# A change to a kernel

A Trainium2 kernel in raw Bass. Each change is traced through the code before it is run; then its result is given, and at the end why.

## The inputs

From the reference program:

~~~python
kernel_name = 'mk_seq_postln_d1_jaxref_r8_83b021'
~~~

The reference program's inputs, by name, type and shape:

~~~text
L0_attn_embeddings: float32 [8, 512, 128]
L0_attn_W_Q: float32 [128, 128]
L0_attn_W_K: float32 [128, 128]
L0_attn_W_V: float32 [128, 128]
L0_ffn_gate_w: float32 [128, 8]
L0_ffn_gate_b: float32 [8]
L0_ffn_w1: float32 [8, 128, 512]
L0_ffn_b1: float32 [8, 512]
L0_ffn_w2: float32 [8, 512, 128]
L0_ffn_b2: float32 [8, 128]
L0_ffn_ln_g: float32 [128]
L0_ffn_ln_b: float32 [128]
~~~

## The kernel

This version passes the check below. Parts that the changes do not touch are left out, as marked.

~~~python
from contextlib import ExitStack
import concourse.bass as bass
from concourse import mybir
F32 = mybir.dt.float32
F16 = mybir.dt.float16
BF16 = mybir.dt.bfloat16
I32 = mybir.dt.int32
U32 = mybir.dt.uint32
U8 = mybir.dt.uint8
ALU = mybir.AluOpType
ACT = mybir.ActivationFunctionType
AX = mybir.AxisListType
P = 128
FIRST = 4
UNROLL = 8
LAG = 4
W1_LAG = 3
AHEAD = 3
W1_AHEAD = 2
# ... lines 20 to 24 left out
def moe_block(nc, emb, W_Q, W_K, W_V, gate_w, gate_b, w1, b1, w2, b2, ln_g, ln_b, out):
    B, S, D = emb.shape
    E, _, F = w1.shape
# ... lines 28 to 35 left out
    NP = len(PARTS)
    REGION = N + P
    SLOTS = REGION * E + (E - 1) * P
    J = N * TOPK // P + E - 1
# ... lines 40 to 42 left out
    BODIES = -(-J // UNROLL)
    LAST = J - (BODIES - 1) * UNROLL
# ... lines 45 to 47 left out
    ROW = D + 2
    GATE, BACK = D, D + 1
    slots = nc.dram_tensor("slots", [SLOTS, ROW], F32, kind="Internal").ap()
    returned = nc.dram_tensor("returned", [TOPK * N + BLOCKS * P, D], F32, kind="Internal").ap()
    ctx = ExitStack()
    with ctx:
# ... lines 54 to 57 left out
        ident = sb("ident", [P, P])
        ident_b = sb("ident_b", [P, P], BF16)
        mask = sb("mask", [P, P], BF16)
        before = sb("before", [P, P], F16)
        ones_h = sb("ones_h", [P, P], F16)
        ones = sb("ones", [P, NP * E])
        eps = sb("eps", [P, 1])
        unused = sb("unused", [P, 1])
# ... lines 66 to 98 left out
        both = sb("both", [P, 2, TB + 1, E], F16)
# ... lines 100 to 118 left out
        expert_of = sb("expert_of", [1, LAG + J + 2], I32)
# ... lines 120 to 122 left out
        w2_all = sb("w2_all", [P, E * FC * D])
# ... lines 124 to 127 left out
        bias_f = sb("bias_f", [LO + E, D])
        bias_t = sb("bias_t", [LO + E, D], F16)
        bias = sb("bias", [P, D], F16)
        RING = 4
        w1_now = sb("w1_now", [P, UNROLL, F])
        slot_x = sb("slot_x", [P, UNROLL, ROW])
        slot_back = sb("slot_back", [P, J], U32)
        slot_gate = sb("slot_gate", [P, 2 * UNROLL])
        slot_xT = sb("slot_xT", [P, RING, P])
        h = sb("h", [P, RING, F])
# ... lines 138 to 140 left out
        pair = sb("pair", [P, TOPK, NT, D])
# ... lines 142 to 145 left out
        bank = [ctx.enter_context(nc.psum_tensor(f"bank{i}", [P, 512], F32)) for i in range(8)]
        A0, A1, S01, S2, S3, T0, T1, O = bank
        score = [S01[:, 0:P], S01[:, P:3 * P], S2[:, 0:3 * P], S3[:, 0:4 * P]]
        ps_of_step = (O, A0, T0, T1)
# ... lines 150 to 155 stand in the diff
        const_ready = sem("const_ready")
        ones_ready = sem("ones_ready")
        w_loaded = sem("w_loaded")
# ... lines 159 to 161 left out
        ew_loaded = sem("ew_loaded")
# ... lines 163 to 166 left out
        v_psum, v_ready = sem("v_psum"), sem("v_ready")
        scores_psum, negmax_ready = sem("scores_psum"), sem("negmax_ready")
        probs_ready = sem("probs_ready")
        pT_psum, pT_ready = sem("pT_psum"), sem("pT_ready")
        attn_psum, attn_read = sem("attn_psum"), sem("attn_read")
# ... lines 172 to 177 left out
        dispatch_ready, numbers_ready = sem("dispatch_ready"), sem("numbers_ready")
# ... lines 179 to 182 left out
        bias_loaded, bias_ready = sem("bias_loaded"), sem("bias_ready")
# ... lines 184 to 189 left out
        first_psum, step_done = sem("first_psum"), sem("step_done")
        slotT_ready, h_ready, y_ready = sem("slotT_ready"), sem("h_ready"), sem("y_ready")
# ... lines 192 to 197 left out
        NCONST, FIRST_CONST = 13 + B, 4
        UNITS = 3
        UNIT = [(0, 1), (2,), (3,)]
        block = ctx.enter_context(nc.Block())
        def xn(t):
            return rows[:, 0, t, 0:D]
# ... lines 204 to 214 left out
        def _(sp):
# ... lines 216 to 218 left out
            def copy_rows(b):
                tiles = slice(b * TB, (b + 1) * TB)
                sp.wait_ge(xn_ready, b + 1)
                sp.dma_start(rows[:, 1, tiles, 0:D], rows[:, 0, tiles, 0:D]).then_inc(rows_copied[b], 16)
            def fill_pads(e, at):
                sp.dma_start(slots[bass.ds(at, P), :], empty[:, e, :]).then_inc(padded_out, 16)
            def pad_rows():
                sp.wait_ge(pads_known, 1)
                _, at = nc.values_load_multi_w_load_instructions(
                    pad_at[0:1, :], engines=[mybir.EngineType.SP], min_val=0, max_val=SLOTS - P,
                    skip_runtime_bounds_check_because="a region has room for a tile behind its last row")
                return at
            def tile_rows(first, n):
                _, at = nc.values_load_multi_w_load_instructions(
                    row_of[0:1, bass.ds(first, n)], engines=[mybir.EngineType.SP], min_val=0, max_val=SLOTS - P,
                    skip_runtime_bounds_check_because="table_link() computes a tile's first row")
                return at
            def tile_experts(first, n):
                _, e = nc.values_load_multi_w_load_instructions(
                    expert_of[0:1, bass.ds(LAG + first, n)], engines=[mybir.EngineType.SP], min_val=0, max_val=E - 1,
                    skip_runtime_bounds_check_because="table_link() computes 0 .. E - 1")
                return e
            def load_w1(j, e):
                sp.wait_ge(step_done, j - UNROLL + 1)
                sp.dma_start(w1_now[:, j % UNROLL, :], w1[bass.ds(e, 1)].rearrange("a p f -> (a p) f")).then_inc(w1_loaded[j % UNROLL], 16)
            def load_slots(s, at):
                sp.dma_start(slot_x[:, s, :], slots[bass.ds(at, P), :]).then_inc(slot_loaded[s], 16)
# ... lines 246 to 249 left out
            def wait_whole(n):
                for r, done in enumerate(returns_to(WHOLE[n])):
# ... lines 252 to 265 left out
            for row, src in ((lng, ln_g), (lnb, ln_b)):
                sp.dma_start(row[:], src.rearrange("(a e) -> a e", a=1).broadcast_to([P, D])).then_inc(small_loaded, 16)
            for e in range(E):
                sp.dma_start(w1_all[:, e, :], w1[e]).then_inc(ew_loaded, 16)
                sp.dma_start(w2_all[:, e * FC * D:(e + 1) * FC * D].rearrange("p (c d) -> p c d", c=FC),
# ... lines 271 to 282 stand in the diff
                    sp.wait_ge(pT_ready, B * UNITS)
                elif s == AHEAD + 3:
                    copy_rows(B - 2)
                load_slots(s, at)
            def body(i):
                tiles = LAST if isinstance(i, int) and i == BODIES - 1 else UNROLL
                at = tile_rows(i * UNROLL, tiles)
                late = isinstance(i, int) and i >= BOUND
                pads = pad_rows() if i == PADS_IN else []
                first_w1 = max(i * UNROLL - W1_LAG, BOUND * UNROLL) if late else 0
                experts = tile_experts(first_w1, i * UNROLL + tiles - W1_LAG - first_w1) if late else []
                for s in range(tiles):
                    j = i * UNROLL + s
                    sp.wait_ge(slot_read, j - (UNROLL - 1))
                    sp.sem_inc(wait_held, 1)
                    if isinstance(i, int) and j == FULL:
                        sp.wait_ge(dispatched[1], 16 * TOPK * (B - FIRST) * TB)
                        sp.wait_ge(padded_out, 16 * E)
                        sp.wait_ge(emptied, 16)
                    load_slots(s, at[s])
                    if i == PADS_IN:
                        fill_pads(s, pads[s])
                    if j == UNROLL + AHEAD - 1:
                        copy_rows(B - 1)
                    if late and j - W1_LAG >= BOUND * UNROLL:
                        load_w1(j - W1_LAG, experts[j - W1_LAG - first_w1])
                    for b, at_j in LOAD_AT.items():
                        if isinstance(i, int) and j == at_j:
                            if b in (0, FIRST):
                                wait_whole(0 if b < FIRST else 1)
                            load_pair(b)
            for i in range(1, BOUND):
                body(i)
            sp.wait_ge(numbers_ready, 2)
            for i in range(BOUND, BODIES):
                body(i)
            for k, e in enumerate(tile_experts(J - W1_LAG, W1_LAG)):
# ... lines 320 to 332 left out
        def _(pe):
            def transpose_x(b):
                pe.wait_ge(x_loaded[b], 16)
                if b:
                    pe.wait_ge(v_ready, b)
                for t in range(TB):
                    m = nc.tensor.transpose(A0[:, t * P:(t + 1) * P], x[:, b * TB + t, :], ident[:])
                m.then_inc(xT_psum, 1)
            def project_g(b):
                pe.wait_ge(xT_ready, b + 1)
                nc.tensor.matmul(A0[:], mqk[:], xT[:], start=True, stop=True).then_inc(g_psum, 1)
            def project_v(b):
                pe.wait_ge(g_ready, b + 1)
                for t in range(TB):
                    m = nc.tensor.matmul(A0[:, t * P:(t + 1) * P], xT[:, t * P:(t + 1) * P], wv[:], start=True, stop=True)
                m.then_inc(v_psum, 1)
            def scores(b):
                pe.wait_ge(g_ready, b + 1)
                if b:
                    pe.wait_ge(probs_ready, b * UNITS)
                for u in range(UNITS):
                    for i in UNIT[u]:
                        nc.tensor.matmul(score[i], gT[:, i * P:(i + 1) * P], xT[:, 0:(i + 1) * P], start=True, stop=False)
                        m = nc.tensor.matmul(score[i][:, i * P:(i + 1) * P], ident_b[:], mask[:], start=False, stop=True)
                    m.then_inc(scores_psum, 1)
            def transpose_probs(b, u):
                bk = (T0, T1, T0)[u]
                pe.wait_ge(probs_ready, b * UNITS + (u + 1))
                if u == 2:
                    pe.wait_ge(pT_ready, b * UNITS + 1)
                elif u == 0 and b:
                    pe.wait_ge(pT_ready, b * UNITS)
                o0 = OFF[UNIT[u][0]]
                for i in UNIT[u]:
                    for j in range(i + 1):
                        o = OFF[i] + j * P
                        m = nc.tensor.transpose(bk[:, o - o0:o - o0 + P], probs[:, o:o + P], ident[:])
                m.then_inc(pT_psum, 1)
            def weigh_values(b, u):
                pe.wait_ge(pT_ready, b * UNITS + (u + 1))
                if u == 0:
                    pe.wait_ge(v_ready, b + 1)
                    if b:
                        pe.wait_ge(attn_read, b)
                for i in UNIT[u]:
                    for j in range(i + 1):
                        o = OFF[i] + j * P
                        m = nc.tensor.matmul(O[:, i * P:(i + 1) * P], probsT[:, o:o + P], v[:, j, :],
                                             start=(j == 0), stop=(j == i))
                if u == UNITS - 1:
                    m.then_inc(attn_psum, 1)
            def transpose_xn(b):
                pe.wait_ge(xn_ready, b + 1)
                if b:
                    pe.wait_ge(logits_read, b)
                    pe.wait_ge(route_read, b)
                else:
                    pe.wait_ge(b1_ready, 1)
                for t in range(TB):
                    m = nc.tensor.transpose(A1[:, t * P:(t + 1) * P], xn(b * TB + t), ident[:])
                m.then_inc(xnT_psum, 1)
            def gate(b):
                pe.wait_ge(xnT_ready, b + 1)
                if b == 0:
                    pe.wait_ge(gate_loaded, 32)
                for t in range(TB):
                    m = nc.tensor.matmul(A1[:, t * E:(t + 1) * E], xnT[:, t * P:(t + 1) * P], gw[:], start=True, stop=True)
                m.then_inc(logits_psum, 1)
            def prefix_sums(b):
                pe.wait_ge(both_ready, b + 1)
                where = prefix_psum
                nc.tensor.matmul(where, before[:], both[:, b % 2, :, :].rearrange("p t e -> p (t e)"), start=True, stop=False)
                for t in range(TB):
                    m = nc.tensor.matmul(where[:, (t + 1) * E:].rearrange("p (t e) -> p t e", e=E), ones_h[:],
                                         both[:, b % 2, t:t + 1, :].broadcast_to([P, TB - t, E]),
                                         start=False, stop=(t == TB - 1))
                m.then_inc(route_psum, 1)
            def transpose_slots(i, s):
# ... lines 411 to 445 stand in the diff
            nc.tensor.transpose(A1[:, P:2 * P], wk[:], ident[:]).then_inc(wT_psum, 1)
            transpose_x(0)
            pe.wait_ge(wT_ready, 1)
            nc.tensor.matmul(A1[:, 2 * P:3 * P], wqkT[:, 0:P], wqkT[:, P:2 * P], start=True, stop=True).then_inc(m_psum, 1)
            pe.wait_ge(m_ready, 1)
            project_g(0)
            project_v(0)
# ... lines 453 to 465 stand in the diff
                pe.wait_ge(slotT_ready, i * UNROLL + (s + 1))
                if late:
                    pe.wait_ge(w1_loaded[s], (i - BOUND) * 16 + 16)
                else:
                    pe.wait_ge(w1_ready, i * UNROLL + (s + 1))
                first = isinstance(i, int) and i == 0
                if not first or s > 2:
                    pe.wait_ge(h_ready, i * UNROLL + (s - 2))
                bank_ = psH_first[s] if first else psH[s % 4]
                for c in range(FC):
                    o, cols = bank_[:, c * P:(c + 1) * P], slice(c * P, (c + 1) * P)
                    m = nc.tensor.matmul(o, w1_now[:, s, cols], slot_xT[:, s % RING, :], start=True, stop=True)
                m.then_inc(step_done, 1)
            def contract(j, s, e):
                pe.wait_ge(h_ready, j + 1)
                if not isinstance(j, int) or j > 3:
# ... lines 482 to 484 left out
                for c in range(FC):
                    w2_c = w2_all[:].bitcast(U8)[:, 4 * c * D:][:, bass.ds(e[0], 4 * D)].bitcast(F32)
                    m = nc.tensor.matmul(o, h[:, s % RING, c * P:(c + 1) * P], w2_c, start=False, stop=(c == FC - 1))
                return m
            def expert_numbers(first, n):
                _, e = nc.values_load_multi_w_load_instructions(expert_of[0:1, bass.ds(first, n)],
# ... lines 491 to 500 stand in the diff
                        transpose_slots(i + 1, s + AHEAD - UNROLL)
                    if not first or s >= LAG:
                        contract(i * UNROLL + s - LAG, (s - LAG) % UNROLL, e[s])
# ... lines 504 to 517 stand in the diff
            pe.wait_ge(numbers_ready, 2)
            with pe.Fori(BOUND, BODIES - 1) as i:
                body(i, late=True)
            body(BODIES - 1, late=True, last=True)
            e = expert_numbers(J, LAG)
            for s in range(LAG):
                contract(J - LAG + s, (J - LAG + s) % UNROLL, e[s]).then_inc(step_done, 1)
        @block.scalar
        def _(act):
            def copy_g(b):
                act.wait_ge(g_psum, b + 1)
                nc.scalar.activation(gT[:], A0[:], ACT.Copy).then_inc(g_ready, 1)
            def copy_v(b):
                act.wait_ge(v_psum, b + 1)
                nc.scalar.activation(v[:].rearrange("p t d -> p (t d)"), A0[:], ACT.Copy).then_inc(v_ready, 1)
            def copy_xnT(b):
                act.wait_ge(xnT_psum, b + 1)
                nc.scalar.activation(xnT[:], A1[:], ACT.Copy).then_inc(xnT_ready, 1)
            def copy_probsT(b, u):
                act.wait_ge(pT_psum, b * UNITS + (u + 1))
                a, n = OFF[UNIT[u][0]], OFF[UNIT[u][-1] + 1] - OFF[UNIT[u][0]]
                nc.scalar.activation(probsT[:, a:a + n], (T0, T1, T0)[u][:, 0:n], ACT.Copy).then_inc(pT_ready, 1)
            def normalise_x(b):
                act.wait_ge(rstd_ready, b + 1)
                for t in range(TB):
                    m = nc.scalar.activation(xn(b * TB + t), z[:, t, :], ACT.Identity, bias=shift[:, t:t + 1], scale=rstd[:, t:t + 1])
                m.then_inc(xn_ready, 1)
            def exponentials(b):
                for u in range(UNITS):
                    act.wait_ge(negmax_ready, b * UNITS + (u + 1))
                    for i in UNIT[u]:
                        col = slice(b * TB + i, b * TB + i + 1)
                        m = nc.scalar.activation(probs[:, OFF[i]:OFF[i + 1]], score[i], ACT.Exp,
                                                 bias=negmax[:, col], accum_out=rowsum[:, col])
                    m.then_inc(probs_ready, 1)
            def copy_xT(b):
                act.wait_ge(xT_psum, b + 1)
                nc.scalar.activation(xT[:], A0[:], ACT.Copy).then_inc(xT_ready, 1)
            def gate_tanh(b):
                tiles = slice(b * TB, (b + 1) * TB)
# ... lines 558 to 582 stand in the diff
            nc.scalar.activation(wqkT[:], A1[:, 0:2 * P], ACT.Copy).then_inc(wT_ready, 1)
            act.wait_ge(m_psum, 1)
            nc.scalar.activation(mqk[:], A1[:, 2 * P:3 * P], ACT.Copy, scale=SCALE).then_inc(m_ready, 1)
            copy_xT(0)
# ... lines 587 to 593 stand in the diff
                                                                engines=[mybir.EngineType.Activation], min_val=0, max_val=E - 1,
                                                                skip_runtime_bounds_check_because="table_link() computes 0 .. E - 1")
                return e
            def take_w1(s, e):
                nc.scalar.activation(w1_now[:, s % UNROLL, :], w1_all[:, bass.ds(e, 1), :].rearrange("p a f -> p (a f)"),
                                     ACT.Copy).then_inc(w1_ready, 1)
            def gelu(j, s, first):
                act.wait_ge(step_done, j + 1)
                bank_ = psH_first[s] if isinstance(j, int) and j < UNROLL else psH[s % 4]
                for c in range(FC):
                    cols = slice(c * P, (c + 1) * P)
                    m = nc.scalar.activation(h[:, s % RING, cols], bank_[:, cols], ACT.Gelu,
                                             bias=b1_cols[:, c:][:, bass.ds(first, 1)])
# ... lines 607 to 613 left out
            def take_root(r):
                act.wait_ge(aggregated, r + 1)
                tiles = root_tiles(r)
                nc.scalar.activation(sum_var[:, tiles].rearrange("p (t a) -> p t a", a=1), sum_moments[:, tiles, 1:2],
                                     ACT.Sqrt, bias=eps[:]).then_inc(rooted, 1)
            def normalise_late(b, r, done, n=TB):
                act.wait_ge(scaled, r + 1)
# ... lines 621 to 640 stand in the diff
                        if j in ROOT_AT:
                            take_root(ROOT_AT.index(j))
                        if j in (NORM_AT, OUT_AT):
                            act.wait_ge(scaled, 1 if j == NORM_AT else 2)
                        t = NORM_FROM + 2 * (j - NORM_AT)
                        if NORM_FROM <= t < EARLY:
                            normalise(t, normed)
                        if j >= OUT_AT:
                            normalise(2 * (j - OUT_AT), res_ready)
# ... lines 650 to 660 stand in the diff
                if i == BOUND:
                    act.wait_ge(numbers_ready, 2)
                body(i, last=(i == BODIES - 1))
# ... lines 664 to 675 left out
        def _(dve):
            vec = nc.vector
            def maxima(b, u):
                dve.wait_ge(scores_psum, b * UNITS + (u + 1))
# ... lines 680 to 682 left out
            def residual(b):
# ... lines 684 to 691 left out
                m.then_inc(attn_read, 1)
            def rsqrt_step(i, r, variance, tmp):
                if i == 0:
                    vec.tensor_scalar(r.bitcast(I32), variance.bitcast(I32), -0.5, RSQRT_MAGIC, ALU.mult, ALU.add)
                elif i in (1, 5):
                    vec.tensor_tensor(tmp, r, r, ALU.mult)
                elif i == 2:
                    vec.tensor_tensor(tmp, tmp, variance, ALU.mult)
                elif i == 3:
                    vec.scalar_tensor_tensor(out=tmp, in0=tmp, scalar=-10.0 / 3.0, in1=tmp, op0=ALU.add, op1=ALU.mult)
                elif i == 4:
                    vec.scalar_tensor_tensor(out=r, in0=tmp, scalar=5.0, in1=r, op0=ALU.add, op1=ALU.mult)
                elif i == 6:
                    vec.scalar_tensor_tensor(out=tmp, in0=tmp, scalar=-0.5 * 0.375 ** 3, in1=variance, op0=ALU.mult, op1=ALU.mult)
                else:
                    vec.scalar_tensor_tensor(out=r, in0=tmp, scalar=1.5 * 0.375, in1=r, op0=ALU.add, op1=ALU.mult)
            def add_ln_b(b):
                x1 = rows[:, 0, b * TB:(b + 1) * TB, 0:D]
# ... lines 710 to 722 stand in the diff
                    dve.wait_ge(attn_read, b + 1)
                    for t in range(TB):
                        vec.bn_stats(stats[:, t, :], z[:, t, :])
                if route is not None:
                    route_link(route, 0)
                if choose:
# ... lines 729 to 732 left out
                if table:
                    first_table(0)
                if norm:
                    for t in range(TB):
                        vec.bn_aggr(moments[:, t, :], stats[:, t, :])
                if route is not None:
                    route_link(route, 1)
                if choose:
# ... lines 741 to 743 left out
                if table:
                    first_table(1)
                if norm:
                    vec.tensor_scalar(var[:].rearrange("p (t a) -> p t a", a=1), moments[:, :, 1:2], EPS, None, ALU.add)
                if route is not None:
                    route_link(route, 2)
                if choose:
# ... lines 751 to 755 left out
                if table:
                    first_table(2)
                if norm:
                    rsqrt_step(0, rstd[:], var[:], square[:])
                if choose:
# ... lines 761 to 764 left out
                if route is not None:
                    route_link(route, 3)
                if norm:
                    dve.drain()
                    rsqrt_step(1, rstd[:], var[:], square[:])
                if choose:
                    if not norm:
                        dve.drain()
                    vec.tensor_tensor(both[:, buf, 0:TB, :], chosen[:, buf, 0, :, :], chosen[:, buf, 1, :, :], ALU.add).then_inc(both_ready, 1)
                if norm:
                    for i in range(2, 8):
                        dve.drain()
# ... lines 777 to 782 stand in the diff
            ROUTE_LINKS = 4
            def route_link(b, q):
                tiles, buf = slice(b * TB, (b + 1) * TB), b % 2
# ... lines 786 to 792 left out
                elif q == 1:
# ... lines 794 to 798 left out
                elif q == 2:
                    vec.tensor_reduce(slot_f[:], picked_place[:].rearrange("p k (t e) -> p (k t) e", e=E), AX.X, ALU.add)
                    dve.wait_ge(egap_ready, b + 1)
                    vec.tensor_scalar(rows[:, 0, tiles, GATE], egap[:, tiles], -0.5, 0.5, ALU.mult, ALU.add)
                else:
                    vec.tensor_copy(slot_of[:, b, :], slot_f[:])
                    vec.tensor_scalar(rows[:, 1, tiles, GATE], egap[:, tiles], 0.5, 0.5, ALU.mult, ALU.add).then_inc(dispatch_ready, 1)
# ... lines 806 to 810 left out
            def split_found(first, n):
                vec.tensor_scalar(row_of[:, first:first + n], found[:, 0:n], 0xFFFF, None, ALU.bitwise_and)
                vec.tensor_scalar(expert_of[:, LAG + first:LAG + first + n], found[:, 0:n], 16, None,
                                  ALU.logical_shift_right).then_inc(numbers_ready, 1)
            def first_table(q):
# ... lines 816 to 818 left out
                elif q == 1:
                    vec.tensor_scalar(full_i[:], full_i[:], -P, None, ALU.bitwise_and)
                elif q == 2:
                    vec.tensor_copy(full[:], full_i[:])
                elif q == 3:
                    vec.tensor_tensor_scan(ends[:, 0:E], ones[0:1, 0:E], full[:], 0.0, ALU.mult, ALU.add)
                    vec.tensor_scalar(skip[:, 0:E], full[:], -1.0, float(REGION) + ONE_EXPERT, ALU.mult, ALU.add)
                elif q == 4:
                    vec.tensor_tensor(some, tiles_by(FULL, E), by_tiles(ends[:, 0:E], FULL, E), ALU.is_ge)
                    vec.tensor_tensor(taken[:], full[:], ends[:, 0:E], ALU.subtract)
                elif q == 5:
                    vec.tensor_tensor(some, some, by_tiles(skip[:, 0:E], FULL, E), ALU.mult)
                    vec.tensor_scalar(taken[:], taken[:], float(FULL * P), 0.0, ALU.add, ALU.max)
                elif q == 6:
                    vec.tensor_reduce(steps[:, 0:FULL], some, AX.X, ALU.add)
                    vec.tensor_tensor(taken[:], taken[:], full[:], ALU.min)
                elif q == 7:
# ... lines 836 to 838 left out
            def rest_table(q):
# ... lines 840 to 843 left out
                elif q == 1:
                    vec.tensor_scalar(up_i[:], up[:], float(P - 1), None, ALU.add)
                elif q == 2:
                    vec.tensor_scalar(up_i[:], up_i[:], -P, None, ALU.bitwise_and)
                elif q == 3:
                    vec.tensor_copy(up[:], up_i[:])
                elif q == 4:
# ... lines 851 to 856 left out
                elif q == 5:
                    vec.tensor_tensor_scan(ends[:], ones[0:1, :], part_rows[:], 0.0, ALU.mult, ALU.add)
                    vec.tensor_tensor(skip[:], part_at[:, 1:NP * E + 1], part_at[:, 0:NP * E], ALU.subtract)
                elif q == 6:
                    vec.tensor_tensor(passed[:], tiles_by(REST, NP * E), by_tiles(ends[:], REST, NP * E), ALU.is_ge)
                    vec.tensor_tensor(skip[:], skip[:], part_rows[:], ALU.subtract)
                elif q == 7:
                    vec.tensor_tensor(skip[:], skip[:], expert_up[:].rearrange("p k e -> p (k e)"), ALU.add)
                elif q == 8:
                    vec.tensor_tensor(passed[:], passed[:], by_tiles(skip[:], REST, NP * E), ALU.mult)
                elif q == 9:
                    vec.tensor_reduce(steps[:], passed[:], AX.X, ALU.add)
                elif q == 10:
                    vec.scalar_tensor_tensor(out=found[:], in0=steps[:], scalar=part_at[:, 0:1], in1=tile_start[:],
                                             op0=ALU.add, op1=ALU.add)
# ... lines 872 to 877 stand in the diff
                    if b > 2:
                        dve.drain()
                        route_link(b - 2, u)
                if b > 2:
                    dve.drain()
                    route_link(b - 2, UNITS)
# ... lines 884 to 893 stand in the diff
                vec.tensor_scalar(bias_f[low, :], bias_f[low, :], BSCALE, None, ALU.mult).then_inc(bias_ready, 1)
                vec.tensor_scalar(bias[0:E, :], bias_f[0:E, :], BSCALE, None, ALU.mult).then_inc(bias_ready, 1)
                dve.wait_ge(bias_ready, 2)
                vec.tensor_copy(bias_t[low, :], bias_f[low, :]).then_inc(bias_ready, 1)
                dve.wait_ge(bias_ready, 3)
                vec.tensor_tensor(bias[low, :], bias_f[low, :], bias_t[low, :], ALU.subtract).then_inc(bias_ready, 2)
# ... lines 900 to 904 left out
            vec.memset(ones[:], 1.0).then_inc(ones_ready, 1)
            dve.wait_ge(ones_ready, 1)
            for u in range(UNITS):
                maxima(0, u)
            dve.wait_ge(const_ready, NCONST)
# ... lines 910 to 912 left out
            step(0)
            dve.wait_ge(gate_loaded, 32)
            for b in range(1, B):
                step(b)
            def weigh(i, s):
                dve.wait_ge(step_done, i * UNROLL + (s + LAG + 1))
# ... lines 919 to 923 left out
            def over(row, n):
                return row[:].rearrange("p (a d) -> p a d", a=1).broadcast_to([P, n, D])
            def minus_mean_times_rstd(tiles):
                return vec.scalar_tensor_tensor(out=sum_shift[:, tiles].rearrange(one, a=1), in0=sum_moments[:, tiles, 0:1],
                                                scalar=-1.0, in1=sum_rstd[:, tiles].rearrange(one, a=1),
                                                op0=ALU.mult, op1=ALU.mult)
            def add_pair(b):
                tiles = slice(b * TB, (b + 1) * TB)
                dve.wait_ge(pair_loaded[b], 16 * TOPK)
                vec.tensor_tensor(pair[:, 0, tiles, :], pair[:, 0, tiles, :], pair[:, 1, tiles, :], ALU.add)
# ... lines 934 to 943 left out
            def plus_x(b):
                tiles = slice(b * TB, (b + 1) * TB)
                vec.tensor_tensor(pair[:, 0, tiles, :], pair[:, 1, tiles, :], rows[:, 0, tiles, 0:D], ALU.add)
            def finish_root(r, shifted=True):
                tiles = root_tiles(r)
                dve.wait_ge(rooted, r + 1)
                m = vec.reciprocal(sum_rstd[:, tiles], sum_var[:, tiles])
# ... lines 951 to 980 left out
            def final_unit(q):
# ... lines 982 to 986 left out
                elif what == "stats":
                    take_stats(b)
                elif what == "aggregate":
# ... lines 990 to 992 left out
                elif what == "centre":
                    centre_times_g(b)
                elif what == "rescale":
                    times_rstd_plus_x(b)
                elif what == "scale":
                    scale_first(b)
                elif what == "plus":
# ... lines 1000 to 1007 left out
            def last_steps():
# ... lines 1009 to 1028 left out
                for t in range(7 * TB + LAST_ACT, 8 * TB):
                    m = vec.tensor_scalar(pair[:, 1, t, :], pair[:, 0, t, :], sum_rstd[:, t:t + 1], sum_shift[:, t:t + 1],
                                          ALU.mult, ALU.add)
# ... lines 1032 to 1051 stand in the diff
                    if j == LN_B_AT:
                        dve.wait_ge(small_loaded, 32)
                        dve.wait_ge(dispatched[0], 16 * TOPK * FIRST * TB)
                        dve.wait_ge(dispatched[1], 16 * TOPK * (B - FIRST) * TB)
                    if LN_B_AT <= j < LN_B_AT + B:
                        add_ln_b(j - LN_B_AT)
                    if j >= FINAL_AT:
                        for q in range(finished_by(j), finished_by(j + 1)):
                            final_unit(q)
# ... lines 1061 to 1063 left out
            body(0, first=True)
            for i in range(1, BODIES):
                body(i, last=(i == BODIES - 1))
            for j in range(J - LAG, J):
# ... lines 1068 to 1070 left out
        def _(pool):
            made = sem("made")
            g_ = nc.gpsimd
            g_.memset(ident[:], 0.0).then_inc(made, 1)
            g_.memset(mask[:], 0.0).then_inc(made, 1)
            pool.wait_ge(made, 2)
            g_.affine_select(out=ident[:], in_=ident[:], compare_op=ALU.not_equal, fill=1.0, base=0,
                             pattern=[[-1, P]], channel_multiplier=1).then_inc(const_ready, 1)
            g_.affine_select(out=mask[:], in_=mask[:], compare_op=ALU.is_ge, fill=MASKED, base=0,
                             pattern=[[-1, P]], channel_multiplier=1).then_inc(const_ready, 1)
            g_.memset(before[:], 1.0).then_inc(const_ready, 1)
            pool.wait_ge(const_ready, 3)
            g_.tensor_copy(ident_b[:], ident[:]).then_inc(const_ready, 1)
            g_.affine_select(out=before[:], in_=before[:], compare_op=ALU.is_gt, fill=0.0, base=0,
                             pattern=[[1, P]], channel_multiplier=-1).then_inc(const_ready, 1)
            g_.memset(ones_h[:], 1.0).then_inc(const_ready, 1)
            small = dict(channel_multiplier=0, allow_small_or_imprecise_dtypes=True)
            g_.iota(expert_id[:], [[1, E]], base=0, **small).then_inc(const_ready, 1)
            g_.iota(tile_start[:], [[P, REST]], base=0, **small).then_inc(const_ready, 1)
            g_.iota(first_place[:], [[REGION, E]], base=0, **small).then_inc(const_ready, 1)
            for b in range(B):
                g_.iota(rows[:, :, b * TB:(b + 1) * TB, BACK], [[N, TOPK], [1, TB]], base=b * S, channel_multiplier=TB,
                        allow_small_or_imprecise_dtypes=True).then_inc(const_ready, 1)
            g_.memset(expert_of[:], 0).then_inc(const_ready, 1)
            g_.memset(bias[:], 0.0).then_inc(const_ready, 1)
# ... lines 1096 to 1098 left out
            g_.iota(empty[:, :, BACK], [[P, BLOCKS]], base=TOPK * N, channel_multiplier=1,
                    allow_small_or_imprecise_dtypes=True).then_inc(const_ready, 1)
# ... lines 1101 to 1104 left out
            g_.affine_select(out=hot, in_=hot, compare_op=ALU.not_equal, fill=1.0 / BSCALE, base=-LO,
                             pattern=[[-1, E], [0, P]], channel_multiplier=1).then_inc(const_ready, 1)
            RETURNS_AHEAD = 3
            def dispatch(b, t):
                for k in range(TOPK):
                    c = k * TB + t
                    g_.indirect_dma_start(slots, bass.IndirectOffsetOnAxis(ap=slot_of[:, b, c:c + 1], axis=0),
                                          rows[:, k, b * TB + t, :], None).then_inc(dispatched[0 if b < FIRST else 1], 16)
# ... lines 1113 to 1144 left out
~~~

## The check

Each version is built for the chip and then run in the instruction-level simulator with its race detector on. The run must end, and the outputs must be finite and agree with the reference within bounds. A version can fail by a data race, a semaphore race, a deadlock, NaN or inf, wrong values, a read of memory that it has not written, or a refusal by the build. The simulator fills memory that was never written with NaN and refuses most reads of bytes that still belong to an earlier tile.

## Change 1, to the kernel above

~~~diff
--- before.py
+++ after.py
@@ -150,6 +150,8 @@
         psH_first, psH = (S2, S3, S01, S2, S3, S01, S2, S3), (S01, S2, S3, A1)
         def psT(s):
             return ps_of_step[(s - AHEAD) % 4][:, 0:P]
+        def psT_of(j, s):
+            return A0[:, j * P:(j + 1) * P] if isinstance(j, int) and j < AHEAD else psT(s)
         def psY(s):
             return ps_of_step[(s + LAG) % 4][:, P:P + D]
         prefix_psum = A1[:, P:P + (TB + 1) * E]
@@ -271,12 +273,15 @@
                              w2[e].rearrange("(c p) d -> p c d", p=P)).then_inc(ew_loaded, 16)
             sp.wait_ge(const_ready, NCONST)
             sp.dma_start(slots[REGION * E:SLOTS, :].rearrange("(j p) w -> p j w", p=P), empty[:, E:BLOCKS, :]).then_inc(emptied, 16)
-            for b in range(B - 2):
+            for b in range(B - 3):
                 copy_rows(b)
             sp.wait_ge(numbers_ready, 1)
-            first_rows = tile_rows(0, UNROLL)
+            first_rows = tile_rows(0, AHEAD + 1)
             sp.wait_ge(dispatched[0], 16 * TOPK * FIRST * TB)
             for s, at in enumerate(first_rows):
+                load_slots(s, at)
+            copy_rows(B - 3)
+            for s, at in enumerate(tile_rows(AHEAD + 1, UNROLL - AHEAD - 1), AHEAD + 1):
                 if s == AHEAD + 1:
                     sp.wait_ge(pT_ready, (B - 1) * UNITS + 1)
                 elif s == AHEAD + 2:
@@ -411,35 +416,46 @@
                 pe.wait_ge(slot_loaded[s], i * 16 + 16)
                 if not isinstance(i, int) or i * UNROLL + s - AHEAD >= LAG + 4:
                     pe.wait_ge(y_ready, i * UNROLL + (s - AHEAD - LAG - 3))
-                return nc.tensor.transpose(psT(s), slot_x[:, s, 0:D], ident[:])
+                return nc.tensor.transpose(psT_of(i if not isinstance(i, int) else i * UNROLL + s, s), slot_x[:, s, 0:D], ident[:])
             def step(b):
-                if b < B - 1:
-                    transpose_x(b + 1)
+                transpose_x(b + 1)
                 transpose_probs(b, 0)
                 transpose_probs(b, 1)
-                if b < B - 1:
-                    project_g(b + 1)
+                project_g(b + 1)
                 if b == 2:
                     prefix_sums(0)
                 weigh_values(b, 0)
                 transpose_probs(b, 2)
                 if b > 2:
                     prefix_sums(b - 2)
-                if b < B - 1:
-                    scores(b + 1)
+                scores(b + 1)
                 weigh_values(b, 1)
                 weigh_values(b, 2)
-                if b == B - 1:
-                    pe.wait_ge(v_ready, B)
-                    pe.wait_ge(pT_ready, B * UNITS)
-                    for s in range(AHEAD):
-                        transpose_slots(0, s).then_inc(first_psum, 1)
                 if b:
                     transpose_xn(b - 1)
-                if b < B - 1:
-                    project_v(b + 1)
+                project_v(b + 1)
                 if b:
                     gate(b - 1)
+            def last_step():
+                b = B - 1
+                transpose_probs(b, 0)
+                transpose_probs(b, 1)
+                weigh_values(b, 0)
+                transpose_probs(b, 2)
+                pe.wait_ge(v_ready, B)
+                for s in range(AHEAD):
+                    transpose_slots(0, s).then_inc(first_psum, 1)
+                prefix_sums(b - 2)
+                weigh_values(b, 1)
+                weigh_values(b, 2)
+                expand(0, 0, False)
+                transpose_xn(b - 1)
+                expand(0, 1, False)
+                gate(b - 1)
+                pe.wait_ge(attn_read, B)
+                pe.wait_ge(slotT_ready, AHEAD)
+                transpose_slots(0, AHEAD)
+                transpose_slots(0, AHEAD + 1)
             pe.wait_ge(const_ready, FIRST_CONST)
             pe.wait_ge(w_loaded, 48)
             nc.tensor.transpose(A1[:, 0:P], wq[:], ident[:])
@@ -453,13 +469,6 @@
             scores(0)
             pe.wait_ge(b1_loaded, 16)
             nc.tensor.transpose(A1[:, 0:E * FC], b1_rows[:], ident[0:E * FC, 0:E * FC]).then_inc(b1_psum, 1)
-            for b in range(B):
-                step(b)
-            pe.wait_ge(ew_loaded, 16 * 2 * E)
-            pe.wait_ge(const_ready, NCONST)
-            pe.wait_ge(bias_ready, 5)
-            pe.wait_ge(numbers_ready, 1)
-            pe.wait_ge(attn_read, B)
             def one_hot(e):
                 return by_expert[:].bitcast(U8)[:, bass.ds(e[1], 2 * P)].bitcast(F16)
             def expand(i, s, late):
@@ -491,10 +500,11 @@
                                                                 engines=[mybir.EngineType.PE], min_val=0, max_val=E - 1,
                                                                 skip_runtime_bounds_check_because="table_link() computes 0 .. E - 1")
                 return [(pe.snap(k * (4 * FC * D)), pe.snap(k * (2 * P))) for k in e]
+            FIRST_EXPANDED = 2
             def body(i, first=False, late=False, last=False):
                 tiles = LAST if last else UNROLL
                 e = expert_numbers(i * UNROLL, tiles)
-                for s in range(tiles):
+                for s in range(FIRST_EXPANDED if first else 0, tiles):
                     if s + AHEAD < tiles:
                         transpose_slots(i, s + AHEAD)
                     elif not last:
@@ -504,14 +514,21 @@
                     if not first and s == 3:
                         pe.wait_ge(route_read, B)
                     expand(i, s, late)
-                    if first and s == 0:
+                    if first and s == 3:
                         prefix_sums(B - 2)
-                    if first and s == 2:
+                    if first and s == 5:
                         transpose_xn(B - 1)
-                    if first and s == 3:
+                    if first and s == 6:
                         gate(B - 1)
-                    if first and s == 5:
+                    if first and s == 7:
                         prefix_sums(B - 1)
+            for b in range(B - 1):
+                step(b)
+            pe.wait_ge(ew_loaded, 16 * 2 * E)
+            pe.wait_ge(const_ready, NCONST)
+            pe.wait_ge(bias_ready, 5)
+            pe.wait_ge(numbers_ready, 1)
+            last_step()
             body(0, first=True)
             with pe.Fori(1, BOUND) as i:
                 body(i)
@@ -558,25 +575,32 @@
                 act.wait_ge(gap_ready, b + 1)
                 nc.scalar.activation(egap[:, tiles], gap[:, tiles], ACT.Tanh, scale=0.5 / TEMPERATURE).then_inc(egap_ready, 1)
             def step(b):
-                if b < B - 1:
-                    copy_xT(b + 1)
+                copy_xT(b + 1)
                 copy_probsT(b, 0)
                 copy_probsT(b, 1)
                 if b == 2:
                     gate_tanh(0)
-                if b < B - 1:
-                    copy_g(b + 1)
+                copy_g(b + 1)
                 if b > 2:
                     gate_tanh(b - 2)
                 copy_probsT(b, 2)
                 if b:
                     normalise_x(b - 1)
-                if b < B - 1:
-                    exponentials(b + 1)
+                exponentials(b + 1)
                 if b:
                     copy_xnT(b - 1)
-                if b < B - 1:
-                    copy_v(b + 1)
+                copy_v(b + 1)
+            def last_step(e):
+                b = B - 1
+                copy_probsT(b, 0)
+                copy_probsT(b, 1)
+                take_w1(0, e[0])
+                nc.scalar.activation(unused[:], ones[:, 0:1], ACT.Gelu)
+                copy_probsT(b, 2)
+                gate_tanh(b - 2)
+                take_w1(1, e[1])
+                normalise_x(b - 1)
+                copy_xnT(b - 1)
             act.wait_ge(ones_ready, 1)
             nc.scalar.activation(egap[:, 0:1], ones[:, 0:1], ACT.Exp)
             act.wait_ge(wT_psum, 1)
@@ -587,7 +611,7 @@
             copy_g(0)
             copy_v(0)
             exponentials(0)
-            for b in range(B):
+            for b in range(B - 1):
                 step(b)
             def expert_numbers(first, n):
                 _, e = nc.values_load_multi_w_load_instructions(expert_of[0:1, bass.ds(first, n)],
@@ -621,20 +645,23 @@
                 for k in range(b * TB, b * TB + n):
                     m = scale_and_shift(k)
                 m.then_inc(done, 1)
-            def body(i, first=False, last=False):
+            def body(i, e=None, last=False):
+                first = e is not None
                 tiles = LAST if last else UNROLL
                 late = isinstance(i, int) and i >= BOUND
                 n = tiles + W1_AHEAD if not isinstance(i, int) or i < BOUND - 1 else tiles
-                e = expert_numbers(i * UNROLL + LAG, n)
+                e = e or expert_numbers(i * UNROLL + LAG, n)
                 for s in range(tiles):
                     if not late and s + W1_AHEAD < n:
                         take_w1(s + W1_AHEAD, e[s + W1_AHEAD])
                     gelu(i * UNROLL + s, s, act.snap(e[s] * FC))
-                    if first and s == 0:
+                    if first and s == 2:
+                        gate_tanh(B - 2)
+                    if first and s == 3:
                         normalise_x(B - 1)
-                    if first and s == 2:
+                    if first and s == 4:
                         copy_xnT(B - 1)
-                    if first and s == 4:
+                    if first and s == 7:
                         gate_tanh(B - 1)
                     if isinstance(i, int):
                         j = i * UNROLL + s
@@ -650,11 +677,9 @@
             act.wait_ge(ew_loaded, 16 * 2 * E)
             act.wait_ge(b1_ready, 1)
             act.wait_ge(numbers_ready, 1)
-            for s, e in enumerate(expert_numbers(LAG, W1_AHEAD)):
-                take_w1(s, e)
-            nc.scalar.activation(unused[:], ones[:, 0:1], ACT.Gelu)
-            gate_tanh(B - 2)
-            body(0, first=True)
+            first_experts = expert_numbers(LAG, UNROLL + W1_AHEAD)
+            last_step(first_experts)
+            body(0, first_experts)
             with act.Fori(1, BOUND - 1) as i:
                 body(i)
             for i in range(BOUND - 1, BODIES):
@@ -710,13 +735,15 @@
                 vec.tensor_tensor(x1, x1, lnb[:].rearrange("p (a d) -> p a d", a=1).broadcast_to([P, TB, D]), ALU.add)
             def copy_slots(j, s):
                 if isinstance(j, int) and j < AHEAD:
-                    dve.wait_ge(first_psum, j + 1)
+                    dve.wait_ge(first_psum, AHEAD)
+                elif isinstance(j, int) and j < 2 * AHEAD:
+                    dve.wait_ge(step_done, AHEAD)
                 else:
                     dve.wait_ge(step_done, j - (AHEAD - 1))
                 vec.tensor_copy(slot_back[:, bass.ds(j, 1)], slot_x[:, s % UNROLL, BACK:ROW])
                 vec.tensor_copy(slot_gate[:, j % (2 * UNROLL):j % (2 * UNROLL) + 1], slot_x[:, s % UNROLL, GATE:BACK]).then_inc(slot_read, 1)
-                vec.tensor_copy(slot_xT[:, s % RING, :], psT(s)).then_inc(slotT_ready, 1)
-            def norm_and_choose(b, norm=True, choose=True, route=None, table=False):
+                vec.tensor_copy(slot_xT[:, s % RING, :], psT_of(j, s)).then_inc(slotT_ready, 1)
+            def norm_and_choose(b, norm=True, choose=True, route=None, table=False, slots=None):
                 c = b - 1
                 ctiles, buf = slice(c * TB, (c + 1) * TB), c % 2
                 if norm:
@@ -777,6 +804,8 @@
                         if table:
                             first_table(i + 1)
                         rsqrt_step(i, rstd[:], var[:], square[:])
+                        if slots and i in slots:
+                            copy_slots(slots[i], slots[i])
                     dve.drain()
                     vec.scalar_tensor_tensor(out=shift[:].rearrange("p (t a) -> p t a", a=1), in0=moments[:, :, 0:1], scalar=-1.0,
                                              in1=rstd[:].rearrange("p (t a) -> p t a", a=1), op0=ALU.mult, op1=ALU.mult).then_inc(rstd_ready, 1)
@@ -872,6 +901,9 @@
                 else:
                     split_found(FULL, REST)
             def step(b):
+                if b == B - 1:
+                    for s in range(AHEAD):
+                        copy_slots(s, s)
                 for u in range(UNITS):
                     if b < B - 1:
                         maxima(b + 1, u)
@@ -884,10 +916,8 @@
                 residual(b)
                 if b == 1:
                     norm_and_choose(1, norm=False)
-                if b == B - 1:
-                    for s in range(AHEAD):
-                        copy_slots(s, s)
-                norm_and_choose(b, choose=b > 1, route=0 if b == 1 else None, table=b - 2 == FIRST - 1)
+                norm_and_choose(b, choose=b > 1, route=0 if b == 1 else None, table=b - 2 == FIRST - 1,
+                                slots={2: AHEAD, 4: AHEAD + 1, 6: AHEAD + 2} if b == B - 1 else None)
             def split_biases():
                 dve.wait_ge(bias_loaded, 32)
                 low = slice(LO, LO + E)
@@ -1032,20 +1062,20 @@
                 m.then_inc(late_ready[7], 1)
             def body(i, first=False, last=False):
                 for s in range(LAST if last else UNROLL):
-                    if not last or s + AHEAD < LAST:
+                    if (not last or s + AHEAD < LAST) and not (first and s < AHEAD):
                         copy_slots(i * UNROLL + s + AHEAD, s + AHEAD)
                     if s >= LAG:
                         weigh(i, s - LAG)
                     elif not first:
                         weigh(i - 1, s - LAG + UNROLL)
-                    if first and s == 3:
+                    if first and s == 6:
                         norm_and_choose(B, norm=False)
-                    if first and s in (6, 7):
-                        for q in (2 * s - 12, 2 * s - 11):
+                    if i == 1 and s in (0, 1):
+                        for q in (2 * s, 2 * s + 1):
                             dve.drain()
                             route_link(B - 1, q)
-                    if isinstance(i, int) and i == 1:
-                        for q in ((0, 1, 2, 3), (4, 5), (6, 7), (8,), (9,), (10, 11), (), ())[s]:
+                    if i == 1:
+                        for q in ((), (), (0, 1, 2, 3), (4, 5), (6, 7), (8,), (9,), (10, 11))[s]:
                             dve.drain()
                             rest_table(q)
                     j = i * UNROLL + s
~~~

### Trace

1. Hunks in order.
 - `psT_of(j, s)`: tiles 0..2 transpose into A0 columns 0:384.
 - SP: rows 0..B-4 are copied first; slots 0..3 are loaded, then `copy_rows(B - 3)`, then slots 4..7.
 - PE: `step` covers b < B-1. `last_step` adds expand 0 and 1 and transposes 3 and 4. The waits on `ew_loaded`, `bias_ready`, `numbers_ready` move ahead of it.
 - PE `body(0)` starts at s=2; the routing calls move to s=3, 5, 6, 7.
 - ACT: `last_step(e)` with `take_w1(0/1)`; body hooks move to s=2, 3, 4, 7; `e` is passed in.
 - DVE: `copy_slots` waits change. Tiles 0..2 are copied at the start of step B-1 and tiles 3..5 inside its norm. `norm_and_choose(B)` moves to s=6, `route_link(B-1)` to i=1 s=0,1, and rest_table two steps later.

 `late_ready[7]` and `8 * TB` suggest B=8, which is used below.

2. Names. PE `last_step` calls `expand`, defined later in the same function but before the call. ACT `last_step` likewise uses `take_w1` after its definition. The parameter `slots` of `norm_and_choose` shadows the DRAM tensor only inside that function, and no printed line there uses the tensor. `e = e or expert_numbers(...)` gets the ten-element list `expert_numbers(4, 10)`, the same range body(0) asked for before. Names close.

3. Is A0 free for tiles 0..2? Its last reader is `copy_v(7)`, and `pe.wait_ge(v_ready, B)` covers it. DVE reads the bank only after `dve.wait_ge(first_psum, AHEAD)`, when all three transposes are complete, so PE does not write the bank × quadrant being read. Tile 4 goes to psT(4) = ps_of_step[1] = A0, after `pe.wait_ge(slotT_ready, AHEAD)`. That closes A0 until contract(1) writes A0[:,P:] at s=5; expand(0,4) has by then waited for slotT_ready 5.

4. The wait `pT_ready, B * UNITS` was removed before the transposes. Tile 5 uses T0 at body s=2. `weigh_values(7, 2)` waits for pT_ready 24 earlier on PE, so T0 and T1 are drained. Tile 3 uses O, behind `attn_read, B`. Closed.

5. Banks of expand 0, 1, 2: S2, S3, S01. `transpose_probs(7, 2)` waits for probs_ready 24, the last exponentials, and these follow the maxima. The score banks are free.

6. Do the copies of tiles 3..5 see finished transposes? They wait for step_done 3, the completion of expand(0,2). PE issues transposes 3, 4 (last_step) and 5 (body s=2) before it, and the Trainium skill states that matmuls start and complete in program order. Tile 6 needs step_done 4, and its transpose precedes expand(0,3). The slot_xT ring: tile 4 overwrites entry 0 (expand 0 done), tile 5 entry 1, tile 6 entry 2 (step_done 4). No race.

7. DVE placement: the copies sit between `rsqrt_step(i, ...)` and the next `dve.drain()`, also for i=6, where step i=7 comes after another drain. The chain of norm reads keeps its drains. `{2: 3, 4: 4, 6: 5}` and skipping s<3 in body(0) give each of 0..10 exactly once. slot_read counts stay in order.

8. Deadlock in step 7? DVE first waits for first_psum 3. PE needs probs_ready 24 (ACT step 6, fed by DVE step 6's maxima), attn_read 7 (residual 6), pT_ready 22 (ACT) and slot_loaded 0..2. SP needs numbers_ready 1 and dispatched[0]: the table runs at DVE step 5 and route 3 runs there too. Then DVE does route_link(5), waiting for prefix_sums(5), which follows the slot transposes and needs both_ready 6 from DVE step 6. Its egap_ready 6 comes from `gate_tanh(b - 2)`, after `copy_probsT(7, 2)`, independent of DVE step 7. Closed.

9. PE onward: expand(0,0) needs w1_ready 1 (`take_w1(0, e[0])`). transpose_xn(6) needs xn_ready 7 (ACT, rstd_ready 7 from step 6), logits_read 6 and route_read 6 (route_link(5) in DVE step 7, before residual). expand(0,1) needs w1_ready 2, issued before normalise_x. gate(6) needs xnT_ready 7, in ACT last_step. attn_read 8 follows attn_psum 8. Transposes 3 and 4 need slot_loaded[3] and [4]: slot 4 follows copy_rows(5), xn_ready 6, and pT_ready 22. Slot 6 waits for xn_ready 7. All reachable.

10. DVE norm(7) stalls at i=2 for step_done 3. expand(0,2) needs w1_ready 3: ACT body s=0 issues `take_w1(2)` before gelu(0). ACT reaches gelu(3) (step_done 4 after slotT_ready 4, h_ready 1), then normalise_x(7) waits for rstd_ready 8, which needs only step_done 3. No circle.

11. Where is route_link(6)? No printed line calls it; lines 1061-1063 before `body(0, first=True)` are left out. If it stands there, it waits for route_psum 7, now after expand(0,3), which needs only slotT_ready 4 (copied in the norm), w1_ready 4 and slot_loaded[6]. gate_tanh(6) comes at ACT s=2, after gelu(2), step_done 3. Reachable. transpose_xn(7) at s=5 needs route_read 7 and xn_ready 8: both are met.

12. s=6: gate(7) needs ACT's copy_xnT(7) at s=4, fed by s=5. DVE s=6 norm(8) reads the logits; PE s=7 prefix_sums(7) needs both_ready 8 from it; expand(0,7) needs slotT_ready 8, copied at s=4. gate_tanh(7) at ACT s=7 follows. DVE i=1 s=0 copies tile 11 after step_done 9, then route_link(7,0). PE's `route_read, B` wait is before expand(1,3), needing only the s=0 link. A1 is not in psH_first, so nothing overwrites the prefix sums early.

13. rest_table starts at i=1, s=2, after links 0..3 at s=0,1, each behind a drain. Links 0..7 end by s=4, before copy of tile 16 at s=5, so a `pads_known` wait at SP body(2) would still be met if those links raise it; the raising line is not shown.

14. Moved PE wait `bias_ready, 5` precedes last_step, so split_biases must run before DVE step 7. Its call is not printed; lines 910-912, right after `const_ready, NCONST`, are unseen. Were it called after the steps, PE and DVE would block. PE never needed it that early before. Pool's dispatch(7) against returns is also unseen; dispatch_ready 8 now arrives after weigh(0,5) rather than weigh(0,3).

15. Weighing: banks, rings and semaphore counts on the printed lines all close. The riskiest new access is the transposes of tiles 3 and 4 into O and A0, closed by `pe.wait_ge(attn_read, B)` and `pe.wait_ge(slotT_ready, AHEAD)`. The residual risk is a deadlock through an unseen line. The forecast is a pass.

Verdict before the run: it passes the check (chance of passing: 80 in 100).

### Result

The version passed the check. It also gave the right result on a Trainium2 chip.

## Why change 1 passed

A near version failed with a data race:

~~~text
PsumBankConflict: PSUM bank conflict (core 0): DVE READ(bank0) and the earlier PE WRITE(bank0) both use PSUM bank 0, partitions 0-31, and nothing orders them: the earlier instruction is PE instruction #382 and engine DVE is only synchronized with PE instructions through #367.
Prior Instruction I-1828 :  PE Matmult wait:S[slot_loaded3]>=16 out=[dt.float32@bank0_set+384:[[512, 128], [1, 128]]] in=[dt.float32@ident_set:[[128, 128], [1, 128]], dt.float32@slot_x_set+390:[[1040, 128], [1, 128]]] start_tensor_calc=True stop_tensor_calc=True is_transpose=True tile_size=(128, 128) tile_position=(0, 0) 
[cut]
~~~

From that version to this one:

~~~diff
--- before.py
+++ after.py
@@ -152,5 +152,5 @@
             return ps_of_step[(s - AHEAD) % 4][:, 0:P]
         def psT_of(j, s):
-            return A0[:, j * P:(j + 1) * P] if isinstance(j, int) and j <= AHEAD else psT(s)
+            return A0[:, j * P:(j + 1) * P] if isinstance(j, int) and j < AHEAD else psT(s)
         def psY(s):
             return ps_of_step[(s + LAG) % 4][:, P:P + D]
@@ -449,10 +449,12 @@
                 weigh_values(b, 1)
                 weigh_values(b, 2)
-                transpose_slots(0, AHEAD)
                 expand(0, 0, False)
                 transpose_xn(b - 1)
-                transpose_slots(0, AHEAD + 1)
                 expand(0, 1, False)
                 gate(b - 1)
+                pe.wait_ge(attn_read, B)
+                pe.wait_ge(slotT_ready, AHEAD)
+                transpose_slots(0, AHEAD)
+                transpose_slots(0, AHEAD + 1)
             pe.wait_ge(const_ready, FIRST_CONST)
             pe.wait_ge(w_loaded, 48)
@@ -504,6 +506,4 @@
                 e = expert_numbers(i * UNROLL, tiles)
                 for s in range(FIRST_EXPANDED if first else 0, tiles):
-                    if first and s == LAG:
-                        pe.wait_ge(attn_read, B)
                     if s + AHEAD < tiles:
                         transpose_slots(i, s + AHEAD)
@@ -736,5 +736,7 @@
             def copy_slots(j, s):
                 if isinstance(j, int) and j < AHEAD:
-                    dve.wait_ge(first_psum, j + 1)
+                    dve.wait_ge(first_psum, AHEAD)
+                elif isinstance(j, int) and j < 2 * AHEAD:
+                    dve.wait_ge(step_done, AHEAD)
                 else:
                     dve.wait_ge(step_done, j - (AHEAD - 1))
~~~

The tightest place is PSUM bank 0, `A0`. PE transposes tiles 0, 1 and 2 into it, DVE copies them out, and PE later puts tile 4 there through `psT(4)`. The deciding rule comes from the message and the PSUM skill page: two engines may not use one bank and quadrant unordered, even at disjoint columns.

Two waits keep it. `dve.wait_ge(first_psum, AHEAD)` holds the first copy until all three transposes are complete. `pe.wait_ge(slotT_ready, AHEAD)` holds PE until all three copies are done. Tile 3 goes to `O`, behind `pe.wait_ge(attn_read, B)`. The copies of tiles 3 to 5 wait for `step_done` 3, after their transposes on PE.

In the near version `j <= AHEAD` also put tile 3 into `A0`. The message's write fits: `bank0_set+384`, `slot_loaded3`, and source offset 390, which is 3 rows of 130. It was issued right after `weigh_values(b, 2)` with no wait for `slotT_ready` 3. DVE was ordered with PE only through #367, while the write is #382. The DVE read is likely a copy of tile 0, 1 or 2, since tile 3's own copy waited for `step_done` 1, which follows #382. The old `first_psum, j + 1` also let DVE read tile 0 beside transposes 1 and 2; the message does not report that pair.

The trace in hindsight. The forecast was right. Step 3 decided it: it names two of the waits on `A0` that separate this version from the near one. Step 6 closes the later copies by PE order and `step_done` 3. Step 3 is inexact in "until contract(1) writes A0[:,P:] at s=5": at s=5 PE first transposes tile 8 into `A0` through `psT(0)`. The wait that step 3 names, `slotT_ready` 5 before `expand(0, 4)`, covers that write too.

Step 11 is false in "needs only slotT_ready 4 (copied in the norm), w1_ready 4 and slot_loaded[6]": `expand(0, 3)` also waits for `h_ready` 1, which step 10 had listed.

Steps 11 and 14 rested on left-out lines for the call of `route_link(6)`, the call of `split_biases` and Pool's later dispatch; step 12 took the place of the `route_read` increment unseen, and step 13 the line that raises `pads_known`. The pass settles that none of these blocks or races in the simulator, and the chip run gave the right result.

To carry over. When a software pipeline's first transposes are packed into one PSUM bank and started earlier, check that the reader waits for the last write of the pack, and that the next write to that bank, at any column, waits for the last read.
